# A change to a kernel

A Trainium2 kernel in raw Bass. Each change is traced through the code before it is run; then its result is given, and at the end why.

## The inputs

The reference program's inputs, by name, type and shape:

~~~text
x: float32 [128, 128, 256]
adj: float32 [128, 128]
L0_gnn_b: float32 [128]
L1_gnn_w_qkv: float32 [256, 768]
L1_gnn_w_proj: float32 [256, 256]
L1_gnn_b_proj: float32 [256]
L1_gnn_ln_gamma: float32 [256]
L1_gnn_ln_beta: float32 [256]
~~~

## The kernel

This version passes the check below.

~~~python
from contextlib import ExitStack
import numpy as np
import concourse.bass as bass
from concourse import mybir
B, N, D = 128, 128, 256
H, HD = 8, 32
G = 4
STEPS = B // G
P = 128
DC = D // P
HC = P // HD
UNITS = G * DC
STACK = 3 * HD
ROWS = STACK + 2
WS = 16.0
MS = 32.0
MASKED = -1e30
SCALE = float(HD) ** -0.5 / (WS * WS)
EPS = 1e-5
SC_SLOTS = 3
SUM_SEL = 2.0 ** -8
ROW_SEL = 2.0 ** -8
OS = WS * ROW_SEL / SUM_SEL
P_SLOTS = 4
PAIRS = 4 * DC * G * N
DMAS = 3 * HC
ACT_CONST = 4
DVE_CONST = 14 + 2 * HC
def build(nc, x, adj, bias0, w_qkv, w_proj, b_proj, gamma, beta, out):
    F32, F16, BF16 = mybir.dt.float32, mybir.dt.float16, mybir.dt.bfloat16
    ALU, ACT, AX = mybir.AluOpType, mybir.ActivationFunctionType, mybir.AxisListType
    with ExitStack() as ctx:
        def sb(name, shape, dt=F32):
            return ctx.enter_context(nc.sbuf_tensor(name, shape, dt))
        def ps(name, shape, dt=F32):
            return ctx.enter_context(nc.psum_tensor(name, shape, dt))
        def sem(name):
            return ctx.enter_context(nc.semaphore(name))
        adj_sb = sb("adj_sb", [P, N])
        w_sb = sb("w_sb", [P, DC, 3 * D])
        wp_sb = sb("wp_sb", [P, DC, D])
        gamma_sb = sb("gamma_sb", [P, D])
        beta_sb = sb("beta_sb", [P, D])
        bproj_sb = sb("bproj_sb", [P, D])
        bproj_r1 = sb("bproj_r1", [P, D])
        bproj_r2 = sb("bproj_r2", [P, D])
        bias0_sb = sb("bias0_sb", [P, 1])
        w_hi = sb("w_hi", [P, DC, 3 * D], F16)
        w_lo = sb("w_lo", [P, DC, 3 * D], F16)
        adjT_hi = sb("adjT_hi", [P, N], F16)
        adjT_lo = sb("adjT_lo", [P, N], F16)
        mask_q = sb("mask_q", [P, HC, N], BF16)
        mask_k = sb("mask_k", [P, HC, N], BF16)
        bp_parts = sb("bp_parts", [P, 3, D], F16)
        bp_rows = sb("bp_rows", [P, D], F16)
        bias_ones = sb("bias_ones", [P, P], F16)
        identf = sb("identf", [P, P])
        ident16 = sb("ident16", [P, P], F16)
        identb = sb("identb", [P, P], BF16)
        sel_sum = sb("sel_sum", [P, UNITS, HD])
        sel_row = sb("sel_row", [P, UNITS, HC, HD], F16)
        lo_pick = sb("lo_pick", [P, HC, UNITS])
        lo_rows = sb("lo_rows", [P, 1])
        wp_hi = sb("wp_hi", [P, DC, D], F16)
        wp_lo = sb("wp_lo", [P, DC, D], F16)
        mhalf = sb("mhalf", [P, G])
        dve_cell = sb("dve_cell", [P, 2])
        pool_cell = sb("pool_cell", [P, 4])
        x_sb = sb("x_sb", [P, 2, G, D])
        y_sb = sb("y_sb", [P, 2, G, D])
        st1 = sb("st1", [P, G, 6])
        mv1 = sb("mv1", [P, G, 2])
        negm1 = sb("negm1", [P, G])
        ve1 = sb("ve1", [P, G])
        rstd1 = sb("rstd1", [P, G])
        z_sb = sb("z_sb", [P, G, D])
        h_hi = sb("h_hi", [P, G, D], F16)
        h_lo = sb("h_lo", [P, G, D], F16)
        hT = sb("hT", [P, 2, DC, G, N], F16)
        amax = sb("amax", [P, G])
        l0 = sb("l0", [P, 2, G])
        v_sb = sb("v_sb", [P, 2, G, D])
        pairs = sb("pairs", [P, 2, DC, 2, G * N], F16)
        stack = sb("stack", [P, 2, 2, H, G, N], F16)
        smax = sb("smax", [P, H, G])
        crow = sb("crow", [H * G, 2, N], F16)
        p_sb = sb("p_sb", [P, P_SLOTS, HC, N])
        pv_sb = sb("pv_sb", [P, G, DC, N])
        rsum = sb("rsum", [P, N])
        rsum16 = sb("rsum16", [P, N], F16)
        rpair = sb("rpair", [P, N], F16)
        oT = sb("oT", [P, G, DC, N])
        oT_hi = sb("oT_hi", [P, G, DC, N], F16)
        oT_lo = sb("oT_lo", [P, G, DC, N], F16)
        o_sb = sb("o_sb", [P, G, D])
        st2 = sb("st2", [P, G, 6])
        mv2 = sb("mv2", [P, G, 2])
        ve2 = sb("ve2", [P, G])
        rstd2 = sb("rstd2", [P, G])
        t_sb = sb("t_sb", [P, G, D])
        sc_ps = [ps(f"sc_ps{i}", [P, HC, N]) for i in range(SC_SLOTS)]
        a_ps = [ps(f"a_ps{i}", [P, G * N]) for i in range(2)]
        sum_ps = ps("sum_ps", [P, 4, N])
        pv_ps = ps("pv_ps", [P, 2 * DC, N])
        o_ps = ps("o_ps", [P, 2, D])
        core_load = sem("core_load")
        c_load = sem("c_load")
        pool_const = sem("pool_const")
        act_const = sem("act_const")
        dve_const = sem("dve_const")
        adjT_ps = sem("adjT_ps")
        x_loaded = sem("x_loaded")
        stats1 = sem("stats1")
        mv1_ready = sem("mv1_ready")
        norm1 = sem("norm1")
        z_ready = sem("z_ready")
        hhi_ready = sem("hhi_ready")
        hlo_ready = sem("hlo_ready")
        hT_psum = sem("hT_psum")
        hT_ready = sem("hT_ready")
        a_psum = sem("a_psum")
        amax_ready = sem("amax_ready")
        l0_ready = sem("l0_ready")
        v_psum = sem("v_psum")
        v_ready = sem("v_ready")
        qk_psum = sem("qk_psum")
        qkhi_ready = sem("qkhi_ready")
        qklo_ready = sem("qklo_ready")
        stacked = [sem(f"stacked{j}") for j in range(DC)]
        s_psum = sem("s_psum")
        smax_ready = sem("smax_ready")
        maxT_psum = sem("maxT_psum")
        chi_ready = sem("chi_ready")
        clo_ready = sem("clo_ready")
        crow_in = sem("crow_in")
        st_psum = sem("st_psum")
        p_ready = sem("p_ready")
        pv_psum = sem("pv_psum")
        pv_ready = sem("pv_ready")
        rsum_ready = sem("rsum_ready")
        rsum16_ready = sem("rsum16_ready")
        rpair_ready = sem("rpair_ready")
        r_psum = sem("r_psum")
        oT_ready = sem("oT_ready")
        ohi_ready = sem("ohi_ready")
        olo_ready = sem("olo_ready")
        o_psum = sem("o_psum")
        o_ready = sem("o_ready")
        stats2 = sem("stats2")
        mv2_ready = sem("mv2_ready")
        norm2 = sem("norm2")
        y_init = sem("y_init")
        y_beta = sem("y_beta")
        y_o = sem("y_o")
        tg_ready = sem("tg_ready")
        y_ready = sem("y_ready")
        stored = sem("stored")
        pool_zero = sem("pool_zero")
        ms_rows = sem("ms_rows")
        xg = x.rearrange("(g b) n d -> g n b d", b=G)
        og = out.rearrange("(g b) n d -> g n b d", b=G)
        def wait(eng, s, value):
            if not isinstance(value, int) or value > 0:
                eng.wait_ge(s, value)
        def pipeline(eng, step):
            step(0, 0, True, False, False, True)
            step(1, 1, True, True, False, True)
            with eng.Fori(2, STEPS - 2, 2) as t:
                step(t, 0, True, True, True, True)
                step(t + 1, 1, True, True, True, True)
            step(STEPS - 2, 0, True, True, True, True)
            step(STEPS - 1, 1, True, True, True, False)
            step(STEPS, 0, False, True, True, False)
            step(STEPS + 1, 1, False, False, True, False)
        block = ctx.enter_context(nc.Block())
        @block.sync
        def _(sp):
            nc.sync.dma_start(x_sb[:, 0], xg[0]).then_inc(x_loaded, 16)
            nc.sync.dma_start(adj_sb[:], adj).then_inc(core_load, 16)
            nc.sync.dma_start(w_sb[:], w_qkv.rearrange("(c p) n -> p c n", p=P)).then_inc(core_load, 16)
            nc.sync.dma_start(wp_sb[:], w_proj.rearrange("(c p) n -> p c n", p=P)).then_inc(c_load, 16)
            nc.sync.dma_start(bias0_sb[:], bias0.rearrange("(p o) -> p o", o=1)).then_inc(c_load, 16)
            for vec, dst in ((gamma, gamma_sb), (beta, beta_sb), (b_proj, bproj_sb)):
                nc.sync.dma_start(dst[:], vec.rearrange("(o d) -> o d", o=1).to_broadcast([P, D])).then_inc(c_load, 16)
            def step(t, par, a, bc, d, prep):
                if bc:
                    for part, done in enumerate((chi_ready, clo_ready)):
                        sp.wait_ge(done, t)
                        row = stack[STACK + part:STACK + part + 1, 1 - par, 0].rearrange("p h b n -> p (h b) n")
                        nc.sync.dma_start(row, crow[:, part]).then_inc(crow_in, 16)
                if a:
                    for j in range(DC):
                        if j == 0:
                            wait(sp, st_psum, UNITS * (t - 1))
                        both = sp.snap(4 * t + 2 * j + 2) if not isinstance(t, int) else 4 * t + 2 * j + 2
                        wait(sp, qkhi_ready, both)
                        wait(sp, qklo_ready, both)
                        for i in range(HC):
                            head = slice(HD * i, HD * (i + 1))
                            high = bass.AP(pairs[:].tensor, HD * i * PAIRS + 2 * j * G * N,
                                           [[PAIRS, HD], [(2 * DC + 1) * G * N, 2], [1, G * N]])
                            for blk, src in enumerate((high, pairs[head, 0, j], pairs[head, 1, j])):
                                dst = stack[blk * HD:(blk + 1) * HD, par, :, HC * j + i]
                                nc.sync.dma_start(dst.rearrange("p s b n -> p s (b n)"), src).then_inc(stacked[j], 16)
            pipeline(sp, step)
        @block.tensor
        def _(pe):
            pe.wait_ge(core_load, 16 * 2)
            pe.wait_ge(pool_const, 1)
            nc.tensor.transpose(sc_ps[0][:, 0, :], adj_sb[:], identf[:]).then_inc(adjT_ps, 1)
            pe.wait_ge(pool_const, 3)
            pe.wait_ge(act_const, 2)
            pe.wait_ge(dve_const, 3)
            def transpose_h(t, b):
                pe.wait_ge(hhi_ready, 4 * t + b + 1)
                pe.wait_ge(hlo_ready, 4 * t + b + 1)
                if b < 2:
                    wait(pe, v_ready, 2 * t - 1 + b)
                else:
                    pe.wait_ge(hT_ready, 4 * t + b - 1)
                to = a_ps[b % 2][:].bitcast(F16)
                for i, (h, c) in enumerate(((h_hi, 0), (h_hi, 1), (h_lo, 0), (h_lo, 1))):
                    mm = nc.tensor.transpose(to[:, i * N:(i + 1) * N], h[:, b, c * P:(c + 1) * P], ident16[:])
                mm.then_inc(hT_psum, 1)
            def layer0(t, i):
                pe.wait_ge(qkhi_ready, 4 * t + i + 1)
                pe.wait_ge(qklo_ready, 4 * t + i + 1)
                for k, (w, h) in enumerate(((adjT_hi, h_hi), (adjT_hi, h_lo), (adjT_lo, h_hi))):
                    mm = nc.tensor.matmul(a_ps[i][:], w[:], h[:, 2 * i:2 * i + 2].rearrange("p b d -> p (b d)"),
                                          start=(k == 0), stop=(k == 2))
                mm.then_inc(a_psum, 1)
            def project_qk(t, c):
                if c == 0:
                    pe.wait_ge(hT_ready, 4 * t + 4)
                if c >= 2:
                    pe.wait_ge(amax_ready, 2 * t + c - 1)
                col = (c % 2) * D + (c // 2) * P
                k = 0
                for w, part in ((w_hi, 0), (w_hi, 1), (w_lo, 0)):
                    for dc in range(DC):
                        mm = nc.tensor.matmul(a_ps[c % 2][:], w[:, dc, col:col + P],
                                              hT[:, part, dc].rearrange("p b n -> p (b n)"),
                                              start=(k == 0), stop=(k == 5))
                        k += 1
                mm.then_inc(qk_psum, 1)
            def project_v(t, i):
                pe.wait_ge(qkhi_ready, 4 * t + 3 + i)
                pe.wait_ge(qklo_ready, 4 * t + 3 + i)
                for bb in range(2):
                    k = 0
                    for part, w in ((0, w_hi), (1, w_hi), (0, w_lo)):
                        for dc in range(DC):
                            mm = nc.tensor.matmul(a_ps[i][:, bb * D:(bb + 1) * D], hT[:, part, dc, 2 * i + bb],
                                                  w[:, dc, 2 * D:3 * D], start=(k == 0), stop=(k == 5))
                            k += 1
                mm.then_inc(v_psum, 1)
            def scores(g, par, u):
                j, b = u // G, u % G
                if b == 0:
                    pe.wait_ge(stacked[j], 16 * DMAS * (g + 1))
                if u < SC_SLOTS:
                    wait(pe, p_ready, UNITS * (g - 1) + (8, 6, 7)[u])
                else:
                    pe.wait_ge(smax_ready, UNITS * g + u - SC_SLOTS + 1)
                to = sc_ps[u % SC_SLOTS]
                nc.tensor.matmul(to[:].rearrange("p h n -> p (h n)"), identb[:],
                                 mask_q[:].rearrange("p h n -> p (h n)"), start=True, stop=False, skip_group_check=True)
                for i in range(HC):
                    h = HC * j + i
                    mm = nc.tensor.matmul(to[:, i], stack[0:STACK, par, 0, h, b], stack[0:STACK, par, 1, h, b],
                                          start=False, stop=True, skip_group_check=True)
                mm.then_inc(s_psum, 1)
            def transpose_max(g):
                pe.wait_ge(smax_ready, UNITS * (g + 1))
                wait(pe, rsum_ready, g)
                nc.tensor.transpose(sum_ps[0:H * G, 1, :], smax[:].rearrange("p h b -> p (h b)"),
                                    identf[:]).then_inc(maxT_psum, 1)
            def scores_T(g, par, u):
                b, j = u // DC, u % DC
                if u == 0:
                    pe.wait_ge(crow_in, 32 * (g + 1))
                if u < SC_SLOTS:
                    pe.wait_ge(smax_ready, UNITS * g + 6 + u)
                else:
                    pe.wait_ge(p_ready, UNITS * g + u - SC_SLOTS + 1)
                to = sc_ps[(UNITS + u) % SC_SLOTS]
                nc.tensor.matmul(to[:].rearrange("p h n -> p (h n)"), identb[:],
                                 mask_k[:].rearrange("p h n -> p (h n)"), start=True, stop=False, skip_group_check=True)
                for i in range(HC):
                    h = HC * j + i
                    mm = nc.tensor.matmul(to[:, i], stack[0:ROWS, par, 1, h, b], stack[0:ROWS, par, 0, h, b],
                                          start=False, stop=True, skip_group_check=True)
                mm.then_inc(st_psum, 1)
            def values(g, par, u):
                b, j = u // DC, u % DC
                pe.wait_ge(p_ready, UNITS * g + u + 1)
                if j == 0:
                    if b % 2 == 0:
                        pe.wait_ge(v_ready, 2 * g + b // 2 + 1)
                    wait(pe, pv_ready, G * g + b)
                if u == 0:
                    wait(pe, oT_ready, G * g)
                    wait(pe, rsum_ready, g)
                    pe.wait_ge(clo_ready, g + 1)
                for i in range(HC):
                    h = HC * j + i
                    nc.tensor.matmul(pv_ps[HD * i:HD * (i + 1), j], v_sb[:, par, b, HD * h:HD * (h + 1)],
                                     p_sb[:, u % P_SLOTS, i], start=True, stop=True)
                for i in range(HC):
                    mm = nc.tensor.matmul(sum_ps[HD * i:HD * (i + 1), 0], sel_sum[:, u], p_sb[:, u % P_SLOTS, i],
                                          start=(u == 0), stop=(u == UNITS - 1), skip_group_check=True)
                mm.then_inc(pv_psum, 1)
            def spread(g, b):
                if b == 0:
                    pe.wait_ge(rpair_ready, g + 1)
                    pe.wait_ge(pv_ready, G * (g + 1))
                else:
                    pe.wait_ge(oT_ready, G * g + b)
                for j in range(DC):
                    mm = nc.tensor.matmul(pv_ps[:, j], sel_row[:, b * DC + j].rearrange("p h d -> p (h d)"), rpair[:],
                                          start=True, stop=True)
                mm.then_inc(r_psum, 1)
            def project_o(g, b):
                pe.wait_ge(ohi_ready, G * g + b + 1)
                pe.wait_ge(olo_ready, G * g + b + 1)
                wait(pe, o_ready, G * g + b)
                nc.tensor.matmul(o_ps[:, 0], bias_ones[:], bp_rows[:], start=True, stop=False)
                for k, (o, w) in enumerate(((oT_hi, wp_hi), (oT_hi, wp_lo), (oT_lo, wp_hi))):
                    for j in range(DC):
                        mm = nc.tensor.matmul(o_ps[:, 0], o[:, b, j], w[:, j], start=False, stop=(k == 2 and j == DC - 1))
                mm.then_inc(o_psum, 1)
            ORDER = ("S0 T0 S1 T1 T2 T3 S2 R0 S3 R1 S4 S5 R2 O0 S6 O1 R3 S7 Q0 O2 M0 Q1 O3 "
                     "L0 L1 E0 E1 E2 Q2 P0 P1 Q3 E3 P2 E4 P3 E5 V0 E6 P4 V1 P5 E7 P6 P7").split()
            def step(t, par, a, bc, d, prep):
                if isinstance(t, int) and t == 1:
                    pe.wait_ge(pool_const, 7)
                    pe.wait_ge(act_const, ACT_CONST)
                    pe.wait_ge(dve_const, DVE_CONST)
                    pe.wait_ge(ms_rows, 2)
                for what in ORDER:
                    kind, i = what[0], int(what[1])
                    if kind == "T" and a:
                        transpose_h(t, i)
                    elif kind == "L" and a:
                        layer0(t, i)
                    elif kind == "Q" and a:
                        project_qk(t, i)
                    elif kind == "V" and a:
                        project_v(t, i)
                    elif kind == "S" and bc:
                        scores(t - 1, 1 - par, i)
                    elif kind == "M" and bc:
                        transpose_max(t - 1)
                    elif kind == "E" and bc:
                        scores_T(t - 1, 1 - par, i)
                    elif kind == "P" and bc:
                        values(t - 1, 1 - par, i)
                    elif kind == "R" and d:
                        spread(t - 2, i)
                    elif kind == "O" and d:
                        project_o(t - 2, i)
            pipeline(pe, step)
        @block.scalar
        def _(act):
            act.wait_ge(adjT_ps, 1)
            nc.scalar.activation(adjT_hi[:], sc_ps[0][:, 0, :], ACT.Copy, scale=WS).then_inc(act_const, 1)
            act.wait_ge(core_load, 16 * 2)
            nc.scalar.activation(w_hi[:], w_sb[:], ACT.Copy, scale=WS).then_inc(act_const, 1)
            def later_constants():
                act.wait_ge(c_load, 16 * 5)
                nc.scalar.activation(wp_hi[:], wp_sb[:], ACT.Copy, scale=WS).then_inc(act_const, 1)
                nc.scalar.activation(bp_parts[:, 0], bproj_sb[:], ACT.Copy).then_inc(act_const, 1)
            def h_high(t, b):
                act.wait_ge(z_ready, G * t + b + 1)
                if b == 0:
                    wait(act, a_psum, 2 * t)
                    wait(act, hT_psum, G * t)
                nc.scalar.activation(h_hi[:, b], z_sb[:, b], ACT.Relu).then_inc(hhi_ready, 1)
            def take_hT(t, b):
                act.wait_ge(hT_psum, G * t + b + 1)
                if b == 0:
                    wait(act, v_psum, 2 * t)
                nc.scalar.activation(hT[:, :, :, b, :],
                                     a_ps[b % 2][:].bitcast(F16)[:, 0:4 * N].rearrange("p (s c n) -> p s c n", s=2, c=DC),
                                     ACT.Copy).then_inc(hT_ready, 1)
            def layer0_numbers(t, par):
                act.wait_ge(amax_ready, 2 * (t + 1))
                nc.scalar.activation(l0[:, par], amax[:], ACT.Relu, bias=bias0_sb[:, 0:1],
                                     scale=1.0 / WS).then_inc(l0_ready, 1)
            def start_y(g, par, b):
                if b == 0:
                    act.wait_ge(l0_ready, g + 1)
                    wait(act, stored, 16 * (g - 1))
                nc.scalar.activation(y_sb[:, par, b], x_sb[:, par, b], ACT.Identity,
                                     bias=l0[:, par, b:b + 1]).then_inc(y_init, 1)
            def load_x(t, par):
                wait(act, y_init, G * (t - 1))
                nc.scalar.dma_start(x_sb[:, par], xg[t]).then_inc(x_loaded, 16)
            def take_v(t, par, i):
                act.wait_ge(v_psum, 2 * t + i + 1)
                nc.scalar.activation(v_sb[:, par, 2 * i:2 * i + 2].rearrange("p b d -> p (b d)"), a_ps[i][:],
                                     ACT.Copy).then_inc(v_ready, 1)
            def qk_high(t, c):
                act.wait_ge(qk_psum, 4 * t + c + 1)
                if c % 2 == 0:
                    wait(act, stacked[c // 2], 16 * DMAS * t)
                nc.scalar.activation(pairs[:, c % 2, c // 2, c % 2], a_ps[c % 2][:], ACT.Copy).then_inc(qkhi_ready, 1)
            def max_high(g):
                act.wait_ge(maxT_psum, g + 1)
                wait(act, crow_in, 32 * g)
                nc.scalar.activation(crow[:, 0], sum_ps[0:H * G, 1, :], ACT.Copy, scale=-1.0 / MS).then_inc(chi_ready, 1)
            def exps(g, u):
                act.wait_ge(st_psum, UNITS * g + u + 1)
                wait(act, pv_psum, UNITS * g + u - P_SLOTS + 1)
                nc.scalar.activation(p_sb[:, u % P_SLOTS], sc_ps[(UNITS + u) % SC_SLOTS][:], ACT.Exp,
                                     scale=SCALE).then_inc(p_ready, 1)
            def take_pv(g, b):
                act.wait_ge(pv_psum, UNITS * g + DC * (b + 1))
                if b == 0:
                    wait(act, oT_ready, G * g)
                nc.scalar.activation(pv_sb[:, b], pv_ps[:, 0:DC], ACT.Copy).then_inc(pv_ready, 1)
            def o_high(g, b):
                act.wait_ge(oT_ready, G * g + b + 1)
                if b == 0:
                    wait(act, o_psum, G * g)
                nc.scalar.activation(oT_hi[:, b], oT[:, b], ACT.Copy).then_inc(ohi_ready, 1)
            def take_o(g, b):
                act.wait_ge(o_psum, G * g + b + 1)
                if b == 0:
                    wait(act, y_o, G * g)
                    wait(act, tg_ready, G * g)
                nc.scalar.activation(o_sb[:, b], o_ps[:, 0], ACT.Copy, scale=1.0 / (OS * WS)).then_inc(o_ready, 1)
            ORDER = ("T0 T1 C0 C1 O0 C2 T2 T3 O1 Y0 C3 Q0 O2 M0 Y1 Q1 Y2 Y3 X0 E0 L0 "
                     "E1 E2 Q2 A0 O3 Q3 E3 H0 E4 A1 H1 H2 E5 E6 V0 A2 H3 E7 A3 V1").split()
            def step(t, par, a, bc, d, prep):
                for what in ORDER:
                    kind, i = what[0], int(what[1])
                    if kind == "Y" and bc:
                        start_y(t - 1, 1 - par, i)
                    elif kind == "T" and a:
                        take_hT(t, i)
                        if isinstance(t, int) and t == 0 and i == G - 1:
                            later_constants()
                            load_x(1, 1)
                    elif kind == "L" and a:
                        layer0_numbers(t, par)
                    elif kind == "Q" and a:
                        qk_high(t, i)
                    elif kind == "V" and a:
                        take_v(t, par, i)
                    elif kind == "M" and bc:
                        max_high(t - 1)
                    elif kind == "E" and bc:
                        exps(t - 1, i)
                    elif kind == "A" and bc:
                        take_pv(t - 1, i)
                    elif kind == "O" and d:
                        take_o(t - 2, i)
                    elif kind == "C" and d:
                        o_high(t - 2, i)
                    elif kind == "X" and prep and not (isinstance(t, int) and t == 0):
                        load_x(t + 1, 1 - par)
                    elif kind == "H" and prep:
                        h_high(t + 1, i)
            for b in range(G):
                h_high(0, b)
            pipeline(act, step)
        @block.vector
        def _(dve):
            nc.vector.memset(mhalf[:], -0.5).then_inc(dve_const, 1)
            def stats_x(t, par):
                dve.wait_ge(x_loaded, 16 * (t + 1))
                wait(dve, mv1_ready, G * t)
                for b in range(G):
                    nc.vector.bn_stats(st1[:, b], x_sb[:, par, b]).then_inc(stats1, 1)
            def aggregate_x(t):
                dve.wait_ge(stats1, G * (t + 1))
                wait(dve, norm1, 3 * t)
                nc.vector.memset(dve_cell[:, 0:1], 0.0)
                for b in range(G):
                    nc.vector.bn_aggr(mv1[:, b], st1[:, b]).then_inc(mv1_ready, 1)
            def h_low(t, b):
                dve.wait_ge(hhi_ready, G * t + b + 1)
                if b == 0:
                    wait(dve, a_psum, 2 * t)
                nc.vector.scalar_tensor_tensor(h_lo[:, b], z_sb[:, b], 0.0, h_hi[:, b], ALU.max,
                                               ALU.subtract).then_inc(hlo_ready, 1)
            def layer0_max(t, i):
                dve.wait_ge(a_psum, 2 * t + i + 1)
                if i == 0:
                    wait(dve, l0_ready, t)
                nc.vector.tensor_reduce(amax[:, 2 * i:2 * i + 2], a_ps[i][:].rearrange("p (b d) -> p b d", b=2), AX.X,
                                        ALU.max).then_inc(amax_ready, 1)
            def qk_low(t, c):
                dve.wait_ge(qkhi_ready, 4 * t + c + 1)
                if c % 2 == 0:
                    wait(dve, stacked[c // 2], 16 * DMAS * t)
                nc.vector.tensor_tensor(pairs[:, 1 - c % 2, c // 2, c % 2], a_ps[c % 2][:], pairs[:, c % 2, c // 2, c % 2],
                                        ALU.subtract).then_inc(qklo_ready, 1)
            def row_max(g, u):
                j, b = u // G, u % G
                dve.wait_ge(s_psum, UNITS * g + u + 1)
                if u == 0:
                    wait(dve, maxT_psum, g)
                nc.vector.tensor_reduce(smax[:, HC * j:HC * (j + 1), b], sc_ps[u % SC_SLOTS][:], AX.X,
                                        ALU.max).then_inc(smax_ready, 1)
            def max_low(g):
                dve.wait_ge(chi_ready, g + 1)
                wait(dve, crow_in, 32 * g)
                nc.vector.scalar_tensor_tensor(crow[:, 1], sum_ps[0:H * G, 1, :], -1.0 / MS, crow[:, 0], ALU.mult,
                                               ALU.subtract).then_inc(clo_ready, 1)
            def invert_sums(g, part):
                if part == 0:
                    dve.wait_ge(pv_psum, UNITS * (g + 1))
                    nc.vector.reciprocal(rsum[:], sum_ps[:, 0, :]).then_inc(rsum_ready, 1)
                elif part == 1:
                    dve.wait_ge(rsum_ready, g + 1)
                    nc.vector.tensor_copy(rsum16[:], rsum[:]).then_inc(rsum16_ready, 1)
                else:
                    dve.wait_ge(rsum16_ready, g + 1)
                    wait(dve, r_psum, G * g)
                    nc.vector.scalar_tensor_tensor(rpair[:], rsum16[:], lo_rows[:, 0:1], rsum[:], ALU.mult,
                                                   ALU.add).then_inc(rpair_ready, 1)
            def scale_o(g, b):
                dve.wait_ge(r_psum, G * g + b + 1)
                dve.wait_ge(pv_ready, G * g + b + 1)
                if b == 0:
                    wait(dve, ohi_ready, G * g)
                    wait(dve, olo_ready, G * g)
                nc.vector.tensor_tensor(oT[:, b], pv_ps[:, 0:DC], pv_sb[:, b], ALU.mult).then_inc(oT_ready, 1)
            def stats_o(g, b):
                dve.wait_ge(o_ready, G * g + b + 1)
                nc.vector.bn_stats(st2[:, b], o_sb[:, b]).then_inc(stats2, 1)
            def aggregate_o(g):
                dve.wait_ge(stats2, G * (g + 1))
                wait(dve, norm2, 2 * g)
                wait(dve, tg_ready, G * g)
                nc.vector.memset(dve_cell[:, 1:2], 0.0)
                for b in range(G):
                    nc.vector.bn_aggr(mv2[:, b], st2[:, b]).then_inc(mv2_ready, 1)
            def finish(g, par, i):
                if i == 0:
                    dve.wait_ge(mv2_ready, G * (g + 1))
                    wait(dve, y_ready, G * g)
                if i == 1:
                    dve.wait_ge(norm2, 2 * (g + 1))
                for b in (i // 2 * 2, i // 2 * 2 + 1):
                    if i % 2 == 0:
                        nc.vector.scalar_tensor_tensor(t_sb[:, b], o_sb[:, b], mv2[:, b, 0:1], gamma_sb[:],
                                                       ALU.subtract, ALU.mult).then_inc(tg_ready, 1)
                    else:
                        dve.wait_ge(tg_ready, G * g + b + 1)
                        dve.wait_ge(y_o, G * g + b + 1)
                        nc.vector.scalar_tensor_tensor(y_sb[:, par, b], t_sb[:, b], rstd2[:, b:b + 1],
                                                       y_sb[:, par, b], ALU.mult, ALU.add).then_inc(y_ready, 1)
            ORDER = ("I0 I1 S0 I2 S1 O0 S2 O1 S3 S4 O2 S5 S6 B0 O3 S7 M0 Q0 Q1 "
                     "L0 L1 X0 X1 Q2 Q3 B1 B2 B3 G0 H0 H1 H2 F0 F1 F2 H3 F3").split()
            def step(t, par, a, bc, d, prep):
                for what in ORDER:
                    kind, i = what[0], int(what[1])
                    if kind == "I" and d:
                        invert_sums(t - 2, i)
                    elif kind == "O" and d:
                        scale_o(t - 2, i)
                    elif kind == "B" and d:
                        stats_o(t - 2, i)
                    elif kind == "G" and d:
                        aggregate_o(t - 2)
                    elif kind == "F" and d:
                        finish(t - 2, par, i)
                    elif kind == "S" and bc:
                        row_max(t - 1, i)
                    elif kind == "M" and bc:
                        max_low(t - 1)
                    elif kind == "L" and a:
                        layer0_max(t, i)
                    elif kind == "Q" and a:
                        qk_low(t, i)
                    elif kind == "X" and prep:
                        if i == 0:
                            stats_x(t + 1, 1 - par)
                        else:
                            aggregate_x(t + 1)
                    elif kind == "H" and prep:
                        h_low(t + 1, i)
            def split_core():
                dve.wait_ge(adjT_ps, 1)
                dve.wait_ge(act_const, 1)
                nc.vector.scalar_tensor_tensor(adjT_lo[:], sc_ps[0][:, 0, :], WS, adjT_hi[:], ALU.mult,
                                               ALU.subtract).then_inc(dve_const, 1)
                dve.wait_ge(core_load, 16 * 2)
                dve.wait_ge(act_const, 2)
                nc.vector.scalar_tensor_tensor(w_lo[:], w_sb[:], WS, w_hi[:], ALU.mult,
                                               ALU.subtract).then_inc(dve_const, 1)
            def later_constants():
                nc.vector.memset(bias_ones[:], OS * WS).then_inc(dve_const, 1)
                nc.vector.memset(bp_rows[:], 0.0).then_inc(dve_const, 1)
                for i in range(HC):
                    nc.vector.tensor_scalar(mask_q[:, i], adj_sb[:], 0.0, MASKED, ALU.is_equal,
                                            ALU.mult).then_inc(dve_const, 1)
                for i in range(HC):
                    nc.vector.tensor_scalar(mask_k[:, i], sc_ps[0][:, 0, :], 0.0, MASKED, ALU.is_equal,
                                            ALU.mult).then_inc(dve_const, 1)
                dve.wait_ge(c_load, 16 * 5)
                dve.wait_ge(act_const, 3)
                nc.vector.scalar_tensor_tensor(wp_lo[:], wp_sb[:], WS, wp_hi[:], ALU.mult,
                                               ALU.subtract).then_inc(dve_const, 1)
                dve.wait_ge(pool_const, 7)
                nc.vector.tensor_reduce(lo_rows[:], lo_pick[:].rearrange("p h u -> p (h u)"), AX.X,
                                        ALU.add).then_inc(dve_const, 1)
                dve.wait_ge(act_const, 4)
                nc.vector.tensor_tensor(bproj_r1[:], bproj_sb[:], bp_parts[:, 0], ALU.subtract).then_inc(dve_const, 1)
                dve.wait_ge(dve_const, DVE_CONST - 6)
                nc.vector.tensor_copy(bp_parts[:, 1], bproj_r1[:]).then_inc(dve_const, 1)
                dve.wait_ge(dve_const, DVE_CONST - 5)
                nc.vector.tensor_tensor(bproj_r2[:], bproj_r1[:], bp_parts[:, 1], ALU.subtract).then_inc(dve_const, 1)
                dve.wait_ge(dve_const, DVE_CONST - 4)
                nc.vector.tensor_copy(bp_parts[:, 2], bproj_r2[:]).then_inc(dve_const, 1)
                dve.wait_ge(dve_const, DVE_CONST - 3)
                for i in range(3):
                    nc.vector.tensor_copy(bp_rows[HD * i:HD * i + 1], bp_parts[HD * i:HD * i + 1, i]).then_inc(dve_const, 1)
            stats_x(0, 0)
            aggregate_x(0)
            split_core()
            for b in range(G):
                h_low(0, b)
            later_constants()
            pipeline(dve, step)
        @block.gpsimd
        def _(pool):
            for i, m in enumerate((identf, ident16, identb)):
                nc.gpsimd.memset(m[:], 0.0).then_inc(pool_zero, 1)
                pool.wait_ge(pool_zero, i + 1)
                nc.gpsimd.affine_select(out=m[:], in_=m[:], compare_op=ALU.not_equal, fill=1.0, base=0,
                                        pattern=[[-1, P]], channel_multiplier=1).then_inc(pool_const, 1)
            def carry_waits(cell):
                nc.gpsimd.tensor_tensor(pool_cell[:, cell:cell + 1], pool_cell[:, 0:1], pool_cell[:, 0:1], ALU.add)
            def invert_std_x(t):
                pool.wait_ge(mv1_ready, G * (t + 1))
                wait(pool, z_ready, G * t)
                carry_waits(1)
                nc.gpsimd.tensor_scalar(negm1[:], mv1[:, :, 0], -1.0, 0.0, ALU.mult, ALU.add).then_inc(norm1, 1)
                nc.gpsimd.tensor_scalar(ve1[:], mv1[:, :, 1], 1.0, EPS, ALU.mult, ALU.add).then_inc(norm1, 1)
                pool.wait_ge(norm1, 3 * t + 2)
                nc.gpsimd.tensor_tensor(rstd1[:], ve1[:], mhalf[:], ALU.pow).then_inc(norm1, 1)
            def normalise_x(t, par, b):
                if b == 0:
                    pool.wait_ge(norm1, 3 * t + 3)
                    wait(pool, hhi_ready, G * t)
                    wait(pool, hlo_ready, G * t)
                    carry_waits(2)
                nc.gpsimd.tensor_scalar(z_sb[:, b], x_sb[:, par, b], negm1[:, b:b + 1], rstd1[:, b:b + 1],
                                        ALU.add, ALU.mult).then_inc(z_ready, 1)
            def o_low(g, b):
                pool.wait_ge(ohi_ready, G * g + b + 1)
                if b == 0:
                    wait(pool, o_psum, G * g)
                nc.gpsimd.tensor_tensor(oT_lo[:, b], oT[:, b], oT_hi[:, b], ALU.subtract).then_inc(olo_ready, 1)
            def add_beta(g, par, b):
                if b == 0:
                    pool.wait_ge(y_init, G * (g + 1))
                nc.gpsimd.tensor_tensor(y_sb[:, par, b], y_sb[:, par, b], beta_sb[:], ALU.add).then_inc(y_beta, 1)
            def add_o(g, par, b):
                pool.wait_ge(o_ready, G * g + b + 1)
                if b == 0:
                    pool.wait_ge(y_beta, G * (g + 1))
                nc.gpsimd.tensor_tensor(y_sb[:, par, b], y_sb[:, par, b], o_sb[:, b], ALU.add).then_inc(y_o, 1)
            def normalise_o(g):
                pool.wait_ge(mv2_ready, G * (g + 1))
                wait(pool, y_ready, G * g)
                carry_waits(3)
                nc.gpsimd.tensor_scalar(ve2[:], mv2[:, :, 1], 1.0, EPS, ALU.mult, ALU.add).then_inc(norm2, 1)
                pool.wait_ge(norm2, 2 * g + 1)
                nc.gpsimd.tensor_tensor(rstd2[:], ve2[:], mhalf[:], ALU.pow).then_inc(norm2, 1)
            def store(g, par):
                pool.wait_ge(y_ready, G * (g + 1))
                nc.gpsimd.dma_start(og[g], y_sb[:, par]).then_inc(stored, 16)
            ORDER = ("C0 C1 Y0 C2 C3 B0 Y1 B1 Y2 B2 "
                     "X0 Z0 B3 Z1 Z2 Y3 N0 Z3 D0").split()
            def step(t, par, a, bc, d, prep):
                for what in ORDER:
                    kind, i = what[0], int(what[1])
                    if kind == "C" and d:
                        o_low(t - 2, i)
                    elif kind == "Y" and d:
                        add_o(t - 2, par, i)
                    elif kind == "B" and bc:
                        add_beta(t - 1, 1 - par, i)
                    elif kind == "X" and prep:
                        invert_std_x(t + 1)
                    elif kind == "Z" and prep:
                        normalise_x(t + 1, 1 - par, i)
                    elif kind == "N" and d:
                        normalise_o(t - 2)
                    elif kind == "D" and d:
                        store(t - 2, par)
            def later_constants():
                nc.gpsimd.memset(sel_sum[:], 0.0).then_inc(pool_zero, 1)
                nc.gpsimd.memset(sel_row[:], 0.0).then_inc(pool_zero, 1)
                nc.gpsimd.memset(lo_pick[:], 0.0).then_inc(pool_zero, 1)
                pool.wait_ge(pool_zero, 7)
                v = sel_sum[:].rearrange("p u (r e) -> p u r e", e=UNITS)
                nc.gpsimd.affine_select(out=v, in_=v, compare_op=ALU.not_equal, fill=SUM_SEL, base=0,
                                        pattern=[[1, UNITS], [0, HD // UNITS], [-1, UNITS]],
                                        channel_multiplier=0).then_inc(pool_const, 1)
                for part in range(2):
                    nc.gpsimd.affine_select(out=sel_row[:], in_=sel_row[:], compare_op=ALU.not_equal, fill=ROW_SEL,
                                            base=-UNITS * part, pattern=[[-1, UNITS], [-HD, HC], [0, HD]],
                                            channel_multiplier=1).then_inc(pool_const, 1)
                    pool.wait_ge(pool_const, 5 + part)
                nc.gpsimd.affine_select(out=lo_pick[:], in_=lo_pick[:], compare_op=ALU.not_equal, fill=-1.0, base=-UNITS,
                                        pattern=[[-HD, HC], [-1, UNITS]], channel_multiplier=1).then_inc(pool_const, 1)
                pool.wait_ge(pool_const, 7)
                for par in range(2):
                    nc.gpsimd.memset(stack[STACK:ROWS, par, 1], MS).then_inc(ms_rows, 1)
                    pool.wait_ge(ms_rows, par + 1)
            nc.gpsimd.memset(pool_cell[:], 0.0).then_inc(pool_zero, 1)
            pool.wait_ge(pool_zero, 4)
            pool.wait_ge(dve_const, 1)
            invert_std_x(0)
            for b in range(G):
                normalise_x(0, 0, b)
            later_constants()
            pool.wait_ge(c_load, 16 * 5)
            pipeline(pool, step)
            pool.wait_ge(stored, 16 * STEPS)
_INS = ["x", "adj", "L0_gnn_b", "L1_gnn_w_qkv", "L1_gnn_w_proj", "L1_gnn_b_proj", "L1_gnn_ln_gamma", "L1_gnn_ln_beta"]
def kernel(**inputs):
    import concourse.bacc as bacc
    from concourse.bass_utils import run_bass_kernel_spmd
    nc = bacc.Bacc("TRN2", target_bir_lowering=False, num_devices=1)
    arrays, args = {}, []
    for name in _INS:
        a = np.ascontiguousarray(inputs[name])
        arrays[f"in_{name}"] = a
        args.append(nc.dram_tensor(f"in_{name}", a.shape, mybir.dt.from_np(a.dtype), kind="ExternalInput").ap())
    out = nc.dram_tensor("out", (B, N, D), mybir.dt.float32, kind="ExternalOutput").ap()
    build(nc, *args, out)
    r = run_bass_kernel_spmd(nc, [arrays], core_ids=[0])
    return r.results[0]["out"]
~~~

## The check

Each version is built for the chip and then run in the instruction-level simulator with its race detector on. The run must end, and the outputs must be finite and agree with the reference within bounds. A version can fail by a data race, a semaphore race, a deadlock, NaN or inf, wrong values, a read of memory that it has not written, or a refusal by the build. The simulator fills memory that was never written with NaN and refuses most reads of bytes that still belong to an earlier tile.

## Change 1, to the kernel above

~~~diff
--- before.py
+++ after.py
@@ -66,6 +66,7 @@
         mhalf = sb("mhalf", [P, G])
         dve_cell = sb("dve_cell", [P, 2])
         pool_cell = sb("pool_cell", [P, 4])
+        act_cell = sb("act_cell", [P, 1])
         x_sb = sb("x_sb", [P, 2, G, D])
         y_sb = sb("y_sb", [P, 2, G, D])
         st1 = sb("st1", [P, G, 6])
@@ -76,7 +77,7 @@
         z_sb = sb("z_sb", [P, G, D])
         h_hi = sb("h_hi", [P, G, D], F16)
         h_lo = sb("h_lo", [P, G, D], F16)
-        hT = sb("hT", [P, 2, DC, G, N], F16)
+        hT = sb("hT", [P, 2, 2, G, DC, N], F16)
         amax = sb("amax", [P, G])
         l0 = sb("l0", [P, 2, G])
         v_sb = sb("v_sb", [P, 2, G, D])
@@ -116,8 +117,7 @@
         z_ready = sem("z_ready")
         hhi_ready = sem("hhi_ready")
         hlo_ready = sem("hlo_ready")
-        hT_psum = sem("hT_psum")
-        hT_ready = sem("hT_ready")
+        hT_in = sem("hT_in")
         a_psum = sem("a_psum")
         amax_ready = sem("amax_ready")
         l0_ready = sem("l0_ready")
@@ -211,17 +211,6 @@
             pe.wait_ge(pool_const, 3)
             pe.wait_ge(act_const, 2)
             pe.wait_ge(dve_const, 3)
-            def transpose_h(t, b):
-                pe.wait_ge(hhi_ready, 4 * t + b + 1)
-                pe.wait_ge(hlo_ready, 4 * t + b + 1)
-                if b < 2:
-                    wait(pe, v_ready, 2 * t - 1 + b)
-                else:
-                    pe.wait_ge(hT_ready, 4 * t + b - 1)
-                to = a_ps[b % 2][:].bitcast(F16)
-                for i, (h, c) in enumerate(((h_hi, 0), (h_hi, 1), (h_lo, 0), (h_lo, 1))):
-                    mm = nc.tensor.transpose(to[:, i * N:(i + 1) * N], h[:, b, c * P:(c + 1) * P], ident16[:])
-                mm.then_inc(hT_psum, 1)
             def layer0(t, i):
                 pe.wait_ge(qkhi_ready, 4 * t + i + 1)
                 pe.wait_ge(qklo_ready, 4 * t + i + 1)
@@ -229,28 +218,30 @@
                     mm = nc.tensor.matmul(a_ps[i][:], w[:], h[:, 2 * i:2 * i + 2].rearrange("p b d -> p (b d)"),
                                           start=(k == 0), stop=(k == 2))
                 mm.then_inc(a_psum, 1)
-            def project_qk(t, c):
+            def project_qk(t, par, c):
                 if c == 0:
-                    pe.wait_ge(hT_ready, 4 * t + 4)
-                if c >= 2:
+                    pe.wait_ge(hT_in, 32 * (t + 1))
+                if c < 2:
+                    wait(pe, v_ready, 2 * t - 1 + c)
+                else:
                     pe.wait_ge(amax_ready, 2 * t + c - 1)
                 col = (c % 2) * D + (c // 2) * P
                 k = 0
                 for w, part in ((w_hi, 0), (w_hi, 1), (w_lo, 0)):
                     for dc in range(DC):
-                        mm = nc.tensor.matmul(a_ps[c % 2][:], w[:, dc, col:col + P],
-                                              hT[:, part, dc].rearrange("p b n -> p (b n)"),
+                        mm = nc.tensor.matmul(a_ps[c % 2][:].rearrange("p (b n) -> p b n", b=G), w[:, dc, col:col + P],
+                                              hT[:, par, part, :, dc],
                                               start=(k == 0), stop=(k == 5))
                         k += 1
                 mm.then_inc(qk_psum, 1)
-            def project_v(t, i):
+            def project_v(t, par, i):
                 pe.wait_ge(qkhi_ready, 4 * t + 3 + i)
                 pe.wait_ge(qklo_ready, 4 * t + 3 + i)
                 for bb in range(2):
                     k = 0
                     for part, w in ((0, w_hi), (1, w_hi), (0, w_lo)):
                         for dc in range(DC):
-                            mm = nc.tensor.matmul(a_ps[i][:, bb * D:(bb + 1) * D], hT[:, part, dc, 2 * i + bb],
+                            mm = nc.tensor.matmul(a_ps[i][:, bb * D:(bb + 1) * D], hT[:, par, part, 2 * i + bb, dc],
                                                   w[:, dc, 2 * D:3 * D], start=(k == 0), stop=(k == 5))
                             k += 1
                 mm.then_inc(v_psum, 1)
@@ -329,7 +320,7 @@
                     for j in range(DC):
                         mm = nc.tensor.matmul(o_ps[:, 0], o[:, b, j], w[:, j], start=False, stop=(k == 2 and j == DC - 1))
                 mm.then_inc(o_psum, 1)
-            ORDER = ("S0 T0 S1 T1 T2 T3 S2 R0 S3 R1 S4 S5 R2 O0 S6 O1 R3 S7 Q0 O2 M0 Q1 O3 "
+            ORDER = ("S0 S1 S2 R0 S3 R1 S4 S5 R2 O0 S6 O1 R3 S7 Q0 O2 M0 Q1 O3 "
                      "L0 L1 E0 E1 E2 Q2 P0 P1 Q3 E3 P2 E4 P3 E5 V0 E6 P4 V1 P5 E7 P6 P7").split()
             def step(t, par, a, bc, d, prep):
                 if isinstance(t, int) and t == 1:
@@ -339,14 +330,12 @@
                     pe.wait_ge(ms_rows, 2)
                 for what in ORDER:
                     kind, i = what[0], int(what[1])
-                    if kind == "T" and a:
-                        transpose_h(t, i)
-                    elif kind == "L" and a:
+                    if kind == "L" and a:
                         layer0(t, i)
                     elif kind == "Q" and a:
-                        project_qk(t, i)
+                        project_qk(t, par, i)
                     elif kind == "V" and a:
-                        project_v(t, i)
+                        project_v(t, par, i)
                     elif kind == "S" and bc:
                         scores(t - 1, 1 - par, i)
                     elif kind == "M" and bc:
@@ -362,6 +351,7 @@
             pipeline(pe, step)
         @block.scalar
         def _(act):
+            act.wait_ge(pool_zero, 4)
             act.wait_ge(adjT_ps, 1)
             nc.scalar.activation(adjT_hi[:], sc_ps[0][:, 0, :], ACT.Copy, scale=WS).then_inc(act_const, 1)
             act.wait_ge(core_load, 16 * 2)
@@ -374,15 +364,16 @@
                 act.wait_ge(z_ready, G * t + b + 1)
                 if b == 0:
                     wait(act, a_psum, 2 * t)
-                    wait(act, hT_psum, G * t)
+                    wait(act, hT_in, 32 * t)
                 nc.scalar.activation(h_hi[:, b], z_sb[:, b], ACT.Relu).then_inc(hhi_ready, 1)
-            def take_hT(t, b):
-                act.wait_ge(hT_psum, G * t + b + 1)
-                if b == 0:
-                    wait(act, v_psum, 2 * t)
-                nc.scalar.activation(hT[:, :, :, b, :],
-                                     a_ps[b % 2][:].bitcast(F16)[:, 0:4 * N].rearrange("p (s c n) -> p s c n", s=2, c=DC),
-                                     ACT.Copy).then_inc(hT_ready, 1)
+            def transpose_h(t, par):
+                wait(act, v_psum, 2 * (t - 1))
+                act.wait_ge(hhi_ready, G * (t + 1))
+                act.wait_ge(hlo_ready, G * (t + 1))
+                nc.scalar.activation(act_cell[:], pool_cell[:, 0:1], ACT.Copy)
+                for part, h in enumerate((h_hi, h_lo)):
+                    nc.scalar.dma_start_transpose(hT[:, par, part].rearrange("p b c n -> p (b c) n"),
+                                                  h[:].rearrange("p b d -> p (b d)")).then_inc(hT_in, 16)
             def layer0_numbers(t, par):
                 act.wait_ge(amax_ready, 2 * (t + 1))
                 nc.scalar.activation(l0[:, par], amax[:], ACT.Relu, bias=bias0_sb[:, 0:1],
@@ -430,18 +421,16 @@
                     wait(act, y_o, G * g)
                     wait(act, tg_ready, G * g)
                 nc.scalar.activation(o_sb[:, b], o_ps[:, 0], ACT.Copy, scale=1.0 / (OS * WS)).then_inc(o_ready, 1)
-            ORDER = ("T0 T1 C0 C1 O0 C2 T2 T3 O1 Y0 C3 Q0 O2 M0 Y1 Q1 Y2 Y3 X0 E0 L0 "
-                     "E1 E2 Q2 A0 O3 Q3 E3 H0 E4 A1 H1 H2 E5 E6 V0 A2 H3 E7 A3 V1").split()
+            ORDER = ("T3 C0 C1 O0 C2 O1 Y0 C3 Q0 O2 M0 Y1 Q1 Y2 Y3 X0 E0 L0 "
+                     "E1 E2 Q2 A0 O3 Q3 E3 H0 E4 A1 H1 H2 E5 E6 V0 A2 H3 E7 A3 V1 W0").split()
             def step(t, par, a, bc, d, prep):
                 for what in ORDER:
                     kind, i = what[0], int(what[1])
                     if kind == "Y" and bc:
                         start_y(t - 1, 1 - par, i)
-                    elif kind == "T" and a:
-                        take_hT(t, i)
-                        if isinstance(t, int) and t == 0 and i == G - 1:
-                            later_constants()
-                            load_x(1, 1)
+                    elif kind == "T" and isinstance(t, int) and t == 0:
+                        later_constants()
+                        load_x(1, 1)
                     elif kind == "L" and a:
                         layer0_numbers(t, par)
                     elif kind == "Q" and a:
@@ -462,8 +451,11 @@
                         load_x(t + 1, 1 - par)
                     elif kind == "H" and prep:
                         h_high(t + 1, i)
+                    elif kind == "W" and prep:
+                        transpose_h(t + 1, 1 - par)
             for b in range(G):
                 h_high(0, b)
+            transpose_h(0, 0)
             pipeline(act, step)
         @block.vector
         def _(dve):
~~~

### Trace

1. The diff, in order.
 - `act_cell` [P,1] is added.
 - `hT` goes from `[P, 2, DC, G, N]` to `[P, 2, 2, G, DC, N]`, indexed parity, part, graph, chunk, node.
 - `hT_psum` and `hT_ready` give way to `hT_in`.
 - The PE's `transpose_h` goes, and T0–T3 leave its order.
 - `project_qk` and `project_v` take `par`, read the new layout, and wait on `hT_in` and `v_ready`.
 - ACT gains `act.wait_ge(pool_zero, 4)`. `h_high` waits on `hT_in`.
 - `take_hT` is replaced by `transpose_h` on ACT: three waits, one small activation, two transposing DMAs.
 - T3 now only runs the constants and `load_x(1, 1)` at t=0. W0 ends the ACT order, and there is one `transpose_h(0, 0)` before the pipeline.

2. Space. `hT` was 2·2·4·128·2 = 4096 bytes per partition and is now 8192. The largest tensors (stack 32768; x, y, v, pairs, p and hT 8192 each; the rest smaller) leave the total near 140 KiB, far below about 208 KiB. Semaphore names fall by one.

3. Are the operands legal for a DMA transpose? The Trainium skill's DMA page asks for an SP or ACT issuer, an SBUF destination, a 2-byte dtype, partitions in multiples of 16 and 32-byte alignment. The issuer is `nc.scalar`, both sides are F16, there are 128 partitions, and blocks are 256 bytes. The source `h[:].rearrange("p b d -> p (b d)")` is [128, 1024] and the destination `p (b c) n` is [128, 8, 128]. Source column b·256 + c·128 + p goes to block 2b+c, partition p. That gives hT[p, par, part, b, c, n] = h[n, b, c·128+p], if the call orders blocks by column, as the shapes suggest. The skill does not say how the builder treats a 3-D destination; a small doubt stays there.

4. Do the readers match the layout? `hT[:, par, part, :, dc]` is [P, 4, 128], with graphs a step of 256 elements apart. The output is `a_ps[c % 2]` viewed [P, 4, 128], 512 fp32, one bank. The order (b n) is as before, so `pairs` receives the same layout. In `project_v`, `hT[:, par, part, 2 * i + bb, dc]` is [P, 128], contiguous and stationary. `par` is a Python integer in every `step` call.

5. Who waits before hT is read? `pe.wait_ge(hT_in, 32 * (t + 1))` in `project_qk(t, par, 0)`. Each trip adds 2·16: 32 after t=0, 64 after t=1, 1024 after t=31. Could a later trip's increments fill the count early, as two DMAs sharing a semaphore can? `transpose_h(t+1)` follows the H entries, and `h_high(t+1, 0)` holds ACT at `wait(act, hT_in, 32 * t)`, called with t+1, so 32(t+1). Trip t is thus fully landed before trip t+1 issues. Both DMAs of one trip are covered by the full 32. No ambiguity remains.

6. Who protects hT from overwrite? `wait(act, v_psum, 2 * (t - 1))`. For t=0 and t=1 it is −2 and 0 and is skipped; those write the two fresh parities. For t=2 it is 2, so both `project_v(0, ...)` are done, and `project_qk(0)` precedes them on the PE, whose matmuls complete in program order. For t=31 it is 60, covering trip 29, the previous user of parity 1.

7. Are h_hi and h_lo complete when the DMA reads them? `hhi_ready >= G*(t+1)` and `hlo_ready >= G*(t+1)` precede it; the first is needed even on ACT because the engine's writes may still be in flight. Does the inserted activation let the DMA slip past those waits? It stands after the three waits in ACT's stream, and the DMA is not issued until the stream has passed them. It might matter if waits fused into the activation were held only in its engine queue; it is taken here that the waits order the stream as written.

8. Are h_hi and h_lo kept until the DMA has read them? h_hi is next written by `h_high(t+1, 0)`, held by 32(t+1) and by `a_psum` 2(t+1) for `layer0`. h_lo is written by `h_low(t+1, 0)` after `hhi_ready` 4(t+1)+1, an increment ACT makes only after that hT_in wait. Transitive, and sufficient.

9. The removed PE waits. `transpose_h` held `hhi_ready` and `hlo_ready`, which also covered `layer0`'s reads of h. `layer0(t)` comes after Q0 and Q1 in the PE order, so it follows `hT_in` 32(t+1), whose DMAs were issued after both counts. `transpose_h` also held `v_ready` for `a_ps`; now `project_qk` has `wait(pe, v_ready, 2 * t - 1 + c)`: at t=1, c=0 it is 1, c=1 is 2; at t=31, 61 and 62. `take_v(t-1, c)` produces exactly that count. For c=2 and 3 the amax waits are unchanged. The old `hT_ready` count that freed a_ps from `take_hT` is moot, since nothing else writes those banks there.

10. The new small activation. It reads `pool_cell[:, 0:1]`. The Pool memset of it is the fourth `pool_zero` increment, and the later memsets follow `pool.wait_ge(pool_zero, 4)`, so 4 means that write. `carry_waits` writes only cells 1, 2 and 3. `act_cell` has no reader, and only ACT writes it, once per trip.

11. Deadlock at the start? Pool reaches 4 with no wait outside its own semaphore. ACT then does adjT_hi, w_hi, four `h_high(0, b)`, and `transpose_h(0, 0)`, which needs hlo_ready 4. DVE gives that after `split_core`, needing only act_const 2. DVE's later waits for act_const 3 and 4 are met by T3 in step 0, which waits only c_load.

12. Deadlock in a middle trip? W0 of step t needs hlo_ready 4(t+2), from DVE's H3, behind F0–F2. Those need norm2 and y_o from Pool, and o_ready from ACT's O entries, all before W0. H3 needs ACT's own H3, also earlier. PE's Q0 of t+1 comes after W0, and no wait ahead of W0 asks for it. On ACT, Q0 still precedes O2, as on the PE. At t=31 `prep` is false and W0 is skipped, leaving 32 transposing trips.

13. Two transposing streams can corrupt each other. Every transposing DMA here is issued from ACT; SP and Pool issue plain DMAs. One stream only. `load_x` shares the queue harmlessly, since it is a plain DMA and x_loaded is its own semaphore.

14. Weighing. No certain or possible fault was found. The riskiest new access is the DMA write into `hT[:, par]` against the PE's reads two trips back, closed by `wait(act, v_psum, 2 * (t - 1))`. The remaining doubt is the builder's handling of the 3-D transpose destination. The forecast is that the version passes.

Verdict before the run: it passes the check (chance of passing: 80 in 100).

### Result

The version passed the check. It also gave the right result on a Trainium2 chip.

## Why change 1 passed

A near version failed with a semaphore race:

~~~text
SemaphoreRace: The program ends on core 0 but no engine of the core is ordered after these semaphore increments. Wait for each on core 0 before the program ends (a plain Pool drain also waits for Pool's own DMAs):
  semaphore $114 cell_in: SP (I-298) (incremented it to 512)
~~~

From that version to this one (the hunks that bear on the fault; 3 others are left out):

~~~diff
--- before.py
+++ after.py
@@ -119,5 +119,4 @@
         hlo_ready = sem("hlo_ready")
         hT_in = sem("hT_in")
-        cell_in = sem("cell_in")
         a_psum = sem("a_psum")
         amax_ready = sem("amax_ready")
@@ -184,16 +183,4 @@
             for vec, dst in ((gamma, gamma_sb), (beta, beta_sb), (b_proj, bproj_sb)):
                 nc.sync.dma_start(dst[:], vec.rearrange("(o d) -> o d", o=1).to_broadcast([P, D])).then_inc(c_load, 16)
-            def transpose_h(t, par):
-                free, done, cell = 2 * (t - 1), G * (t + 1), 16 * t
-                if not isinstance(t, int):
-                    free, done, cell = sp.snap(free), sp.snap(done), sp.snap(cell)
-                wait(sp, v_psum, free)
-                sp.wait_ge(hhi_ready, done)
-                sp.wait_ge(hlo_ready, done)
-                wait(sp, cell_in, cell)
-                nc.sync.dma_start(sp_cell[0:1], bias0.rearrange("(p o) -> p o", o=1)[0:1]).then_inc(cell_in, 16)
-                for part, h in enumerate((h_hi, h_lo)):
-                    nc.sync.dma_start_transpose(hT[:, par, part].rearrange("p b c n -> p (b c) n"),
-                                                h[:].rearrange("p b d -> p (b d)")).then_inc(hT_in, 16)
             def step(t, par, a, bc, d, prep):
                 if bc:
@@ -216,7 +203,4 @@
                                 dst = stack[blk * HD:(blk + 1) * HD, par, :, HC * j + i]
                                 nc.sync.dma_start(dst.rearrange("p s b n -> p s (b n)"), src).then_inc(stacked[j], 16)
-                if prep:
-                    transpose_h(t + 1, 1 - par)
-            transpose_h(0, 0)
             pipeline(sp, step)
         @block.tensor
@@ -382,4 +367,12 @@
                     wait(act, hT_in, 32 * t)
                 nc.scalar.activation(h_hi[:, b], z_sb[:, b], ACT.Relu).then_inc(hhi_ready, 1)
+            def transpose_h(t, par):
+                wait(act, v_psum, 2 * (t - 1))
+                act.wait_ge(hhi_ready, G * (t + 1))
+                act.wait_ge(hlo_ready, G * (t + 1))
+                nc.scalar.activation(act_cell[:], pool_cell[:, 0:1], ACT.Copy)
+                for part, h in enumerate((h_hi, h_lo)):
+                    nc.scalar.dma_start_transpose(hT[:, par, part].rearrange("p b c n -> p (b c) n"),
+                                                  h[:].rearrange("p b d -> p (b d)")).then_inc(hT_in, 16)
             def layer0_numbers(t, par):
                 act.wait_ge(amax_ready, 2 * (t + 1))
@@ -459,6 +452,9 @@
                     elif kind == "H" and prep:
                         h_high(t + 1, i)
+                    elif kind == "W" and prep:
+                        transpose_h(t + 1, 1 - par)
             for b in range(G):
                 h_high(0, b)
+            transpose_h(0, 0)
             pipeline(act, step)
         @block.vector
~~~

The rule comes from the message: some engine must be ordered after every DMA's semaphore increment before the program ends.

In the near version, SP issued a small DMA before each pair of transposes, with `.then_inc(cell_in, 16)`. One initial call plus 31 prepared steps make 32 trips, so the count ends at 512. The only wait was `wait(sp, cell_in, cell)` with `cell` = 16·t, at most 16·31 = 496. Nobody waited for 512, as the message says of `cell_in`.

Here `cell_in` is gone. The filler before the transposes is `nc.scalar.activation(act_cell[:], pool_cell[:, 0:1], ACT.Copy)`, which increments nothing. The remaining increments of `transpose_h` are on `hT_in`, 2·16 per trip, 1024 in all, and `pe.wait_ge(hT_in, 32 * (t + 1))` asks for 1024 at t=31.

Reuse could also have broken. `wait(act, v_psum, 2 * (t - 1))` keeps a parity of `hT` until its readers finish. `wait(act, hT_in, 32 * t)` in `h_high` keeps `h_hi` until both DMAs land, and `h_low` follows through `hhi_ready`. The Trainium skill's DMA page says that only the full count means landed data, and this gate also keeps two trips from sharing the count.

The trace in hindsight. The forecast was right. Steps 5, 6 and 8 decided it: full counts before the reads, parity reuse, and `h_hi`/`h_lo` kept until landed. Step 5 recounts to 32, 64 and 1024; step 6 to 60 at t=31; step 9 to 61 and 62.

Step 11 is false in "needing only act_const 2": `split_core` also waits `adjT_ps` 1 and `core_load` 32, and `h_low` waits `hhi_ready`. The conclusion stands, since all are met earlier. Step 1 is loose in saying that `project_v` waits on `hT_in` and `v_ready`: only `project_qk` gained those waits, and `project_v` keeps its `qkhi_ready` and `qklo_ready` waits and follows `project_qk` on the PE.

No step asks whether each last increment is waited for at the program's end, the near version's fault; step 5's 1024 answers it for `hT_in` without saying so. Steps 3 and 14 left the 3-D transpose destination, and its block order, to a guess; the pass, on the chip too, settles both.

To carry over. When a change adds or moves DMAs that increment a semaphore, compute the final count and find a wait that reaches it; a wait that only guards the next trip leaves the last increment unwaited.
